# A change to a kernel

A Trainium2 kernel in raw Bass. Each change is traced through the code before it is run; then its result is given, and at the end why.

## The inputs

The reference program's inputs, by name, type and shape:

~~~text
x: float32 [32, 256, 128]
adj: float32 [32, 256, 256]
L0_gnn_W_t: float32 [128, 128]
L0_gnn_b_t: float32 [128]
L0_gnn_W_h: float32 [128, 128]
L0_gnn_theta: float32 [128, 128]
L1_gnn_eps: float32 [1]
L1_gnn_W1: float32 [128, 256]
L1_gnn_b1: float32 [256]
L1_gnn_W2: float32 [256, 128]
L1_gnn_b2: float32 [128]
L2_gnn_w_se: float32 [3, 128]
L2_gnn_b_se: float32 [3]
L2_gnn_conv1_w: float32 [128, 128, 1]
L2_gnn_bn1_g: float32 [128]
L2_gnn_bn1_b: float32 [128]
L2_gnn_bn1_m: float32 [128]
L2_gnn_bn1_v: float32 [128]
L2_gnn_conv2_w: float32 [128, 128, 17]
L2_gnn_bn2_g: float32 [128]
L2_gnn_bn2_b: float32 [128]
L2_gnn_bn2_m: float32 [128]
L2_gnn_bn2_v: float32 [128]
L2_gnn_w_msg: float32 [128, 128]
L2_gnn_b_msg: float32 [128]
L2_gnn_w_ih: float32 [384, 256]
L2_gnn_b_ih: float32 [384]
L2_gnn_w_hh: float32 [384, 128]
L2_gnn_b_hh: float32 [384]
L3_gnn_W_q: float32 [128, 128]
L3_gnn_W_k: float32 [128, 128]
L3_gnn_W_v: float32 [128, 128]
L3_gnn_W_e: float32 [8, 1]
L3_gnn_W_o: float32 [128, 128]
~~~

## The kernel

This version passes the check below. Parts that the changes do not touch are left out, as marked.

~~~python
from contextlib import ExitStack
import concourse.bass as bass
from concourse import mybir
F32 = mybir.dt.float32
F32R = mybir.dt.float32r
BF16 = mybir.dt.bfloat16
ALU = mybir.AluOpType
ACT = mybir.ActivationFunctionType
AX_X = mybir.AxisListType.X
P = 128
BATCH = 32
N = 256
D = 128
T = N // P
HEADS = 8
HD = D // HEADS
GH = 4
TAPS = 17
PAD = TAPS // 2
HALF = 64
# ... lines 21 to 28 stand in the diff
START, WIDTH, TOTAL = {}, {}, 0
# ... lines 30 to 35 stand in the diff
        def sb(name, shape, dt=F32):
            return ctx.enter_context(nc.sbuf_tensor(name, shape, dt))
        def sem(name):
            return ctx.enter_context(nc.semaphore(name))
        consts = sb("consts", [P, TOTAL])
# ... lines 41 to 46 stand in the diff
        ident16 = sb("ident16", [P, P], BF16)
        we_ident = sb("we_ident", [P, HEADS, P], F32R)
        bn_rstd = sb("bn_rstd", [P, 2])
        bn_scale = sb("bn_scale", [P, 2])
        bn_mean = sb("bn_mean", [P, 2])
        bn_bias = sb("bn_bias", [P, 2])
# ... lines 53 to 56 left out
        x_in = sb("x_in", [P, 2, T, D])
        xT_in = sb("xT_in", [P, 2, N])
        adj_in = sb("adj_in", [P, 2, T, N])
        adjT_in = sb("adjT_in", [P, 2, T, N])
        adjT_att = sb("adjT_att", [P, T * N])
        adj_round = sb("adj_round", [P, 2, T * N], F32R)
        mask = sb("mask", [P, 2, T * N], BF16)
        maskT = sb("maskT", [P, 2, T * N], BF16)
# ... lines 65 to 67 left out
        x_less1 = sb("x_less1", [P, T, D])
        hom_in = sb("hom_in", [P, T, D])
        gate_het = sb("gate_het", [P, T, 2 * D])
# ... lines 71 to 75 left out
        relu_part = sb("relu_part", [P, T, D])
# ... lines 77 to 81 left out
        x1 = sb("x1", [P, T, D])
        x1T = sb("x1T", [P, N])
        x1_b2 = sb("x1_b2", [P, T, D])
        hT = sb("hT", [P, N])
# ... lines 86 to 91 stand in the diff
        dist_l = sb("dist_l", [P, N])
        dist_r = sb("dist_r", [P, N])
        msg_pre = sb("msg_pre", [P, T, D])
        msg = sb("msg", [P, T, D])
        near = sb("near", [P, T * N])
# ... lines 97 to 103 stand in the diff
        r_hn = sb("r_hn", [P, N])
        n_pre = sb("n_pre", [P, N])
        nT = sb("nT", [P, N])
        x_less_n = sb("x_less_n", [P, N])
        z_part = sb("z_part", [P, N])
        n_plus_x = sb("n_plus_x", [P, N])
# ... lines 110 to 115 stand in the diff
        k_lo = sb("k_lo", [P, 2, N], F32R)
        kh_head = sb("kh_head", [P, HEADS, N], F32R)
        kl_head = sb("kl_head", [P, HEADS, N], F32R)
        v_one = sb("v_one", [P, T, HEADS, 32])
# ... lines 120 to 122 left out
        inv_sum = sb("inv_sum", [P, T * HEADS])
# ... lines 124 to 126 left out
        la, lb, lc = (ctx.enter_context(nc.psum_tensor(f"layer_bank{i}", [P, 512], F32)) for i in range(3))
        score = ctx.enter_context(nc.psum_tensor("score_banks", [P, 4, 512], F32))
        att = ctx.enter_context(nc.psum_tensor("att_bank", [P, 512], F32))
        products = """
            const_loaded conv2_loaded setup_dve setup_pool setup_chain pool_chain pool_passed sp_passed dve_passed
# ... lines 132 to 140 stand in the diff
        ready = {name: sem(f"{name}_ready") for name in products}
        y_ready = [sem(f"y{k}_ready") for k in range(4)]
        stats_ready = [sem(f"stats{k}_ready") for k in range(4)]
        moments_ready = [sem(f"moments{k}_ready") for k in range(4)]
# ... lines 145 to 147 left out
        def wait(eng, semaphore, count):
            if not isinstance(count, int) or count > 0:
                eng.wait_ge(semaphore, count)
# ... lines 151 to 205 left out
        def _(pool):
            links = [0]
            def link(instruction):
                links[0] += 1
                instruction.then_inc(ready["pool_chain"], 1)
                pool.wait_ge(ready["pool_chain"], links[0])
# ... lines 212 to 216 left out
            def layer_norm(k, n, n2):
                pool.wait_ge(moments_ready[k], n2)
                pool.nop().then_inc(ready["pool_passed"], 1)
                pool.tensor_scalar(var_eps[k][:], moments[k][:, :, 1], EPS, None, ALU.add).then_inc(var_eps_ready[k], 1)
                pool.wait_ge(var_eps_ready[k], n)
                pool.tensor_tensor(rstd[k][:], var_eps[k][:], minus_half[:], ALU.pow).then_inc(rstd_ready[k], 1)
            def body(s, buf, front, layers, attention, finish):
                f, n, m, e = count(pool, s + 2), count(pool, s + 1), count(pool, s), count(pool, s - 1)
                f2, n2, m2, e2 = count(pool, s * 2 + 4), count(pool, s * 2 + 2), count(pool, s * 2), count(pool, s * 2 - 2)
                if attention:
                    layer_norm(2, m, m2)
                if layers:
                    pool.wait_ge(ready["x1"], n2)
                    pool.tensor_tensor(x1_b2[:], x1[:], const("b2_row").rearrange("p (o d) -> p o d", o=1).broadcast_to([P, T, D]),
                                       ALU.add).then_inc(ready["x1_b2"], 1)
                if front:
                    pool.wait_ge(ready["deg"], f)
                    pool.nop().then_inc(ready["pool_passed"], 1)
                    pool.tensor_scalar(deg_eps[:], deg[:], 1e-6, None, ALU.add).then_inc(ready["deg_eps"], 1)
                    pool.wait_ge(ready["deg_eps"], f)
# ... lines 237 to 260 stand in the diff
                    pool.wait_ge(ready["nT"], n)
                    pool.tensor_tensor(n_plus_x[:], nT[:], x2T[:], ALU.add).then_inc(ready["n_plus_x"], 1)
            steps(pool, body)
        @block.scalar
        def _(act):
            act.wait_ge(ready["setup_dve"], 1)
            def body(s, buf, front, layers, attention, finish):
                f, n, m, e = count(act, s + 2), count(act, s + 1), count(act, s), count(act, s - 1)
                def high_of_head(h):
                    act.activation(kh_head[:, h], k_hi[:, h // GH].bitcast(F32), ACT.Copy,
                                   scale=const("head_rows", h % GH, 1)).then_inc(ready["kh_head"], 1)
                def exponentials(h, step=s):
                    act.wait_ge(ready["biased"], step * HEADS - (HEADS - 1 - h))
                    act.activation(weights[:, h % 3], weights[:, h % 3], ACT.Exp).then_inc(ready["weight"], 1)
                if layers:
                    act.wait_ge(ready["x1_pT"], n)
                    act.activation(x1T[:], la[:, 0:N], ACT.Copy).then_inc(ready["x1T"], 1)
                if finish:
                    exponentials(7, s - 1)
                if layers:
                    act.wait_ge(ready["hid_p"], n)
                    for k in range(2):
                        act.activation(hidT[:, k], lc[:, k * N:(k + 1) * N], ACT.Relu, bias=const("b1", k, 1)).then_inc(ready["hidT"], 1)
                if finish:
                    act.wait_ge(ready["pv"], s * HEADS - HEADS)
# ... lines 286 to 292 stand in the diff
                    act.activation(hom_in[:, 0], la[:, 0:D], ACT.Copy, scale=norm[:, 0:1]).then_inc(ready["hom_in"], 1)
                    act.wait_ge(ready["proj0"], s * 2 + 4)
                    act.activation(hom_in[:, 1], lc[:, 0:D], ACT.Copy, scale=norm[:, 1:2]).then_inc(ready["hom_in"], 1)
                if finish:
                    act.wait_ge(ready["o_pT"], e)
                    act.activation(oT_all[:], score[:, 2, 0:N], ACT.Copy).then_inc(ready["oT_all"], 1)
# ... lines 299 to 310 stand in the diff
                    act.wait_ge(ready["v_p"], m)
                    act.activation(v_one[:, :, :, 0:HD], att[:, 0:N].rearrange("p (t h d) -> p t h d", t=T, h=HEADS), ACT.Copy).then_inc(ready["v_one"], 1)
                    high_of_head(2)
                    high_of_head(3)
                if layers:
                    act.wait_ge(ready["conv1_p"], n)
                    for dst, name in ((c1_hi[:, PAD:PAD + N], "c1_hi"), (c1[:], "c1")):
                        act.activation(dst, lb[:, 0:N], ACT.Relu, bias=bn_bias[:, 0:1], scale=bn_scale[:, 0:1]).then_inc(ready[name], 1)
                    act.wait_ge(ready["se_p"], n)
                    act.activation(dist_r[32:64], lc[32:64, 0:N], ACT.Square, bias=const("bse")[32:64]).then_inc(ready["dist_act"], 1)
                    act.activation(dist_l[64:96], lc[64:96, 0:N], ACT.Square, bias=const("bse")[64:96]).then_inc(ready["dist_act"], 1)
                if attention:
                    for h in range(4, HEADS):
                        high_of_head(h)
                if front:
                    act.wait_ge(ready["gate_het"], s * 2 + 4)
                    act.activation(gate_tanh[:], gate_het[:, :, D:2 * D], ACT.Tanh, scale=0.5).then_inc(ready["gate_tanh"], 1)
# ... lines 328 to 333 stand in the diff
                    act.wait_ge(ready["max_pT"], m)
                    for g in range(2):
                        act.activation(q_shift[HALF:HALF + 32, g], att[HALF:HALF + 32, 0:N], ACT.Copy, scale=-1.0).then_inc(ready["shift"], 1)
                if front:
                    act.wait_ge(ready["mixed"], f)
                    act.activation(mixed_exp[:], mixed[:], ACT.Exp).then_inc(ready["mixed_exp"], 1)
                if attention:
                    exponentials(0)
                    exponentials(1)
# ... lines 343 to 351 stand in the diff
                if layers:
                    act.wait_ge(ready["r_p"], n)
                    act.activation(r_tanh[:], lc[:, 0:N], ACT.Tanh, bias=gate_bias[:, 0:1], scale=0.5).then_inc(ready["r_tanh"], 1)
                    act.wait_ge(ready["z_p"], n)
                    act.activation(z_tanh[:], la[:, 0:N], ACT.Tanh, bias=gate_bias[:, 1:2], scale=0.5).then_inc(ready["z_tanh"], 1)
                    act.wait_ge(ready["n_pre"], n)
                    act.activation(nT[:], n_pre[:], ACT.Tanh, bias=const("bih", 2, 1)).then_inc(ready["nT"], 1)
# ... lines 359 to 363 left out
        def _(dve):
            links = [0]
            def link(instruction):
                links[0] += 1
                instruction.then_inc(ready["setup_chain"], 1)
                dve.wait_ge(ready["setup_chain"], links[0])
# ... lines 370 to 374 left out
            link(dve.memset(v_one[:], 0.0))
            link(dve.memset(v_one[:, :, :, HD:HD + 1], 1.0))
            link(dve.memset(dist_l[32:64], -0.5))
            link(dve.memset(dist_r[64:96], -0.5))
            dve.wait_ge(ready["const_loaded"], 16)
            link(dve.tensor_copy(ident16[:], const("ident")))
            for h in range(HEADS):
                link(dve.tensor_scalar(we_ident[:, h], const("ident"), const("we", h, 1), None, ALU.mult))
                link(dve.tensor_scalar(kl_head[HALF:P, h], kl_head[HALF:P, h].bitcast(F32), const("shift_rows", h, 1)[HALF:P], None, ALU.add))
            dve.wait_ge(ready["setup_pool"], 2)
            for k, bn in enumerate(("bn1", "bn2")):
                link(dve.tensor_tensor(bn_scale[:, k:k + 1], bn_rstd[:, k:k + 1], const(bn, 0, 1), ALU.mult))
                link(dve.tensor_tensor(bn_mean[:, k:k + 1], const(bn, 2, 1), bn_scale[:, k:k + 1], ALU.mult))
                link(dve.tensor_tensor(bn_bias[:, k:k + 1], const(bn, 1, 1), bn_mean[:, k:k + 1], ALU.subtract))
# ... lines 389 to 394 stand in the diff
            dve.nop().then_inc(ready["setup_dve"], 1)
            def moments_of(k, n2, src):
                for t in range(T):
                    dve.bn_stats(stats[k][:, t], src(t)).then_inc(stats_ready[k], 1)
                dve.wait_ge(stats_ready[k], n2)
                dve.nop().then_inc(ready["dve_passed"], 1)
                for t in range(T):
                    dve.bn_aggr(moments[k][:, t], stats[k][:, t]).then_inc(moments_ready[k], 1)
            def normalise(k, n, n2, dst, src, name):
                dve.wait_ge(moments_ready[k], n2)
                dve.wait_ge(rstd_ready[k], n)
                for t in range(T):
                    dve.tensor_scalar(dst[:, t], src(t), moments[k][:, t, 0:1], rstd[k][:, t:t + 1],
                                      ALU.subtract, ALU.mult).then_inc(ready[name], 1)
            def body(s, buf, front, layers, attention, finish):
                f, n, m, e = count(dve, s + 2), count(dve, s + 1), count(dve, s), count(dve, s - 1)
                f2, n2, m2, e2 = count(dve, s * 2 + 4), count(dve, s * 2 + 2), count(dve, s * 2), count(dve, s * 2 - 2)
                heads = [s * HEADS - (HEADS - 1 - h) for h in range(HEADS)]
                def maximum(pair):
                    dve.wait_ge(ready["s1_p"], s * 4 - (3 - pair))
                    banks = score[:, 2 * (pair % 2):2 * (pair % 2) + 2].rearrange("p h (t j) -> p h t j", t=T)
                    dst = maxima[:, :, HALF + 2 * pair:HALF + 2 * pair + 2].rearrange("p t h -> p h t")
                    dve.tensor_reduce(dst, banks, AX_X, ALU.max).then_inc(ready["maxima"], 1)
# ... lines 418 to 427 stand in the diff
                    dve.wait_ge(ready["hom_in"], s * 2 + 3 + t)
                    dve.tensor_tensor(gate_het[:, t], bank[:, D:3 * D], const("het_bt_row"), ALU.add).then_inc(ready["gate_het"], 1)
                if layers:
                    dve.wait_ge(ready["agg1"], n)
# ... lines 432 to 451 stand in the diff
                    dve.reciprocal(inv_sum[:].rearrange("p (a o) -> p a o", o=1), by_head[:, :, HD:HD + 1]).then_inc(ready["inv_sum"], 1)
                    dve.wait_ge(ready["inv_sum"], e)
                    dve.tensor_tensor(o[:].rearrange("p t (h d) -> p (t h) d", d=HD), by_head[:, :, 0:HD],
                                      inv_sum[:].rearrange("p (a o) -> p a o", o=1).broadcast_to([P, T * HEADS, HD]), ALU.mult
                                      ).then_inc(ready["o"], 1)
                if front:
                    gate_and_het(0, la)
                if layers:
                    normalise(1, n, n2, x2, lambda t: y[1][:, t], "x2")
                if front:
                    gate_and_het(1, lc)
                if attention:
# ... lines 464 to 469 stand in the diff
                if finish:
                    dve.wait_ge(ready["wo_p"], e)
                    dve.tensor_tensor(y[3][:], score[:, 2, N:2 * N].rearrange("p (t d) -> p t d", t=T), x3[:, buf], ALU.add).then_inc(y_ready[3], 1)
                    dve.wait_ge(y_ready[3], e)
                    moments_of(3, e2, lambda t: y[3][:, t])
                if layers:
                    dve.wait_ge(ready["se_p"], n)
                    for dst in (dist_l, dist_r):
                        dve.tensor_scalar(dst[0:32], lc[0:32, 0:N], const("bse")[0:32], None, ALU.add).then_inc(ready["dist_dve"], 1)
                    dve.wait_ge(ready["msg_p"], n)
                    dve.tensor_tensor(msg_pre[:], la[:, 0:N].rearrange("p (t d) -> p t d", t=T),
                                      const("bmsg_row").rearrange("p (o d) -> p o d", o=1).broadcast_to([P, T, D]), ALU.add
                                      ).then_inc(ready["msg_pre"], 1)
# ... lines 483 to 490 left out
                    dve.tensor_tensor(c1_lo[:, PAD:PAD + N], c1[:], c1_hi[:, PAD:PAD + N].bitcast(F32), ALU.subtract).then_inc(ready["c1_lo"], 1)
# ... lines 492 to 497 left out
                if front:
                    dve.wait_ge(ready["agg0"], f)
                    dve.wait_ge(ready["gate_het"], f2)
                    for t in range(T):
                        dve.scalar_tensor_tensor(out=hom_het[:, t], in0=att[:, t * D:(t + 1) * D], scalar=norm[:, t:t + 1], in1=gate_het[:, t, 0:D],
                                                 op0=ALU.mult, op1=ALU.subtract).then_inc(ready["hom_het"], 1)
                if attention:
                    maximum(3)
                if front:
                    dve.wait_ge(ready["hom_het"], f2)
                    dve.wait_ge(ready["gate_tanh"], f)
                    dve.scalar_tensor_tensor(out=gated[:], in0=gate_tanh[:], scalar=1.0, in1=hom_het[:], op0=ALU.add,
                                             op1=ALU.mult).then_inc(ready["gated"], 1)
                if attention:
                    for h in range(4, HEADS):
                        low_of_head(h)
                if front:
                    dve.wait_ge(ready["gated"], f)
# ... lines 516 to 521 stand in the diff
                    dve.wait_ge(ready["adjT_att"], s * 16)
                    bias(0)
                    bias(1)
                if front:
                    dve.wait_ge(ready["mixed"], f)
                    dve.wait_ge(ready["x_less1"], f)
                    dve.scalar_tensor_tensor(out=relu_part[:], in0=mixed[:], scalar=0.0, in1=x_less1[:], op0=ALU.max,
                                             op1=ALU.add).then_inc(ready["relu_part"], 1)
                if attention:
                    bias(2)
                if layers:
                    dve.wait_ge(ready["conv2_p"], n)
                    dve.scalar_tensor_tensor(out=conv_sum[:], in0=lb[:, 0:N], scalar=bn_scale[:, 1:2], in1=x2T[:], op0=ALU.mult,
                                             op1=ALU.add).then_inc(ready["conv_sum"], 1)
                if front:
                    dve.wait_ge(ready["relu_part"], f)
                    dve.wait_ge(ready["mixed_exp"], f)
                    dve.scalar_tensor_tensor(out=y[0][:], in0=mixed_exp[:], scalar=1.0, in1=relu_part[:], op0=ALU.min,
# ... lines 540 to 548 stand in the diff
                    dve.wait_ge(ready["gn_p"], n)
                    dve.tensor_scalar(hn_half[:], lb[:, N:2 * N], const("bhh", 2, 1), 0.5, ALU.add, ALU.mult).then_inc(ready["hn_half"], 1)
                if front:
                    normalise(0, f, f2, x1, lambda t: y[0][:, t], "x1")
                if layers:
                    dve.wait_ge(ready["hn_half"], n)
                    dve.wait_ge(ready["r_tanh"], n)
                    dve.scalar_tensor_tensor(out=r_hn[:], in0=r_tanh[:], scalar=1.0, in1=hn_half[:], op0=ALU.add,
                                             op1=ALU.mult).then_inc(ready["r_hn"], 1)
                    dve.wait_ge(ready["r_hn"], n)
                    dve.tensor_tensor(n_pre[:], lb[:, 0:N], r_hn[:], ALU.add).then_inc(ready["n_pre"], 1)
                if attention:
                    bias(5)
                if layers:
                    dve.wait_ge(ready["nT"], n)
                    dve.tensor_tensor(x_less_n[:], x2T[:], nT[:], ALU.subtract).then_inc(ready["x_less_n"], 1)
                    dve.wait_ge(ready["x_less_n"], n)
                    dve.wait_ge(ready["z_tanh"], n)
                    dve.scalar_tensor_tensor(out=z_part[:], in0=z_tanh[:], scalar=1.0, in1=x_less_n[:], op0=ALU.add,
                                             op1=ALU.mult).then_inc(ready["z_part"], 1)
                if attention:
                    bias(6)
                if layers:
                    dve.wait_ge(ready["z_part"], n)
# ... lines 573 to 580 stand in the diff
            pe.wait_ge(ready["setup_dve"], 1)
            def turn(dst, src, name):
                for t in range(T):
                    last = pe.transpose(dst[:, t * P:(t + 1) * P], src(t), const("ident"))
                last.then_inc(ready[name], 1)
            def body(s, buf, front, layers, attention, finish):
                f, n, m, e = count(pe, s + 2), count(pe, s + 1), count(pe, s), count(pe, s - 1)
                n2 = count(pe, s * 2 + 2)
                heads = [s * HEADS - (HEADS - 1 - h) for h in range(HEADS)]
                def scores_for_maxima(pair):
                    for h in (2 * pair, 2 * pair + 1):
                        bank = score[:, h % 4]
                        pe.matmul(bank, ident16[:], mask[:, 1 - buf], start=True, stop=False)
                        pe.matmul(bank, we_ident[:, h], adj_round[:, 1 - buf], start=False, stop=False)
                        pe.wait_ge(ready["kh_head"], heads[h])
                        for t in range(T):
# ... lines 597 to 608 stand in the diff
                        last = pe.matmul(cols, kl_head[:, h, t * P:(t + 1) * P], q_shift[:, h // GH], start=False, stop=t == T - 1)
                    last.then_inc(ready["s2_p"], 1)
                def weigh(h, step=s):
                    pe.wait_ge(ready["weight"], step * HEADS - (HEADS - 1 - h))
                    rows = 32 * (h % GH)
                    for t in range(T):
                        last = pe.matmul(att[rows:rows + 32, (h // GH) * N:(h // GH + 1) * N], v_one[:, t, h],
                                         weights[:, h % 3, t * N:(t + 1) * N], start=t == 0, stop=t == T - 1)
                    last.then_inc(ready["pv"], 1)
                def project(t, bank):
                    pe.matmul(bank[:, 0:3 * D], xT_in[:, 1 - buf, t * P:(t + 1) * P], const("w0"), start=True, stop=True
                              ).then_inc(ready["proj0"], 1)
                def conv2_pass(w, c, first=False, final=False):
                    for k in range(TAPS):
                        last = pe.matmul(lb[:, 0:N], w[:, k * D:(k + 1) * D], c[:, k:k + N],
                                         start=first and k == 0, stop=final and k == TAPS - 1)
                    if final:
# ... lines 626 to 637 stand in the diff
                        pe.wait_ge(ready["z_tanh"], m)
                        pe.wait_ge(ready["n_pre"], m)
                    turn(la, lambda t: x1[:, t], "x1_pT")
                    for k in range(T):
# ... lines 642 to 653 stand in the diff
                        last = pe.matmul(lc[:, k * N:(k + 1) * N], const("w1", k * P, P), hT[:], start=True, stop=True)
                    last.then_inc(ready["hid_p"], 1)
                if front:
# ... lines 657 to 662 stand in the diff
                    for t in range(T):
                        for k in range(2):
                            last = pe.matmul(lb[:, t * D:(t + 1) * D], hidT[:, k, t * P:(t + 1) * P], const("w2", k * D, D),
                                             start=k == 0, stop=k == 1)
                    last.then_inc(ready["out1_p"], 1)
                if finish:
                    pe.wait_ge(ready["oT"], e)
                    for t in range(T):
                        for g in range(2):
                            last = pe.transpose(score[:, 1, (2 * t + g) * P:(2 * t + g + 1) * P], oT[:, g, t * P:(t + 1) * P], const("ident"))
# ... lines 673 to 687 stand in the diff
                    pe.wait_ge(ready["oT_all"], e)
# ... lines 689 to 710 stand in the diff
                    pe.wait_ge(ready["k_lo"], m)
                    scores_for_maxima(0)
                    if finish:
                        pe.wait_ge(y_ready[3], e)
                    scores_for_maxima(1)
                if layers:
                    pe.wait_ge(ready["c1_hi"], n)
                    pe.wait_ge(ready["c1"], n)
                    conv2_pass(conv2_hi, c1_hi, first=True)
# ... lines 720 to 722 left out
                if front:
# ... lines 724 to 726 left out
                    for t in range(T):
                        for k in range(T):
                            last = pe.matmul(att[:, t * D:(t + 1) * D], adjT_in[:, 1 - buf, k, t * P:(t + 1) * P], hom_in[:, k],
                                             start=k == 0, stop=k == T - 1)
                    last.then_inc(ready["agg0"], 1)
                if layers:
                    pe.wait_ge(ready["dist_dve"], n2)
                    pe.wait_ge(ready["dist_act"], n2)
                    for t in range(T):
                        last = pe.matmul(lc[:, t * N:(t + 1) * N], dist_l[0:96, t * P:(t + 1) * P], dist_r[0:96], start=True, stop=True)
# ... lines 737 to 750 left out
                if attention:
                    pe.wait_ge(ready["shift"], s * 2)
                    pe.wait_ge(ready["q_copy"], m)
                    scores(0)
                    scores(1)
                    scores(2)
                if layers:
                    pe.wait_ge(ready["msg"], n)
                    pe.wait_ge(ready["nearT"], n)
                    for k in range(T):
                        last = pe.matmul(la[:, 0:N], msg[:, k], nearT[:, k * N:(k + 1) * N], start=k == 0, stop=k == T - 1)
                    last.then_inc(ready["nmp_p"], 1)
                if attention:
                    weigh(0)
                    scores(3)
                    weigh(1)
# ... lines 767 to 787 stand in the diff
    import numpy as np
    import concourse.bacc as bacc
    from concourse.bass_utils import run_bass_kernel_spmd
    a = {name: np.asarray(v) for name, v in inputs.items()}
# ... lines 792 to 796 left out
    wse = np.zeros((D, P), w_se.dtype)
    bse = np.zeros((P, 1), b_se.dtype)
    for start in (0, 32, 64):
        wse[:, start:start + 3] = w_se.T
# ... lines 801 to 810 left out
    parts = {
        "w0": np.concatenate([a["L0_gnn_theta"], a["L0_gnn_W_h"], a["L0_gnn_W_t"]], 1),
        "w1": a["L1_gnn_W1"],
        "w2": tiles(a["L1_gnn_W2"]),
        "conv1": a["L2_gnn_conv1_w"][:, :, 0].T,
        "wmsg": a["L2_gnn_w_msg"].T,
        "wih": tiles(a["L2_gnn_w_ih"].T),
# ... lines 818 to 852 left out
~~~

## The check

Each version is built for the chip and then run in the instruction-level simulator with its race detector on. The run must end, and the outputs must be finite and agree with the reference within bounds. A version can fail by a data race, a semaphore race, a deadlock, NaN or inf, wrong values, a read of memory that it has not written, or a refusal by the build. The simulator fills memory that was never written with NaN and refuses most reads of bytes that still belong to an earlier tile. The race detector takes semaphore waits and drains, with what follows from them, as order. Queue order serves between TensorE's matmuls and transposes, except in the row-tile case below; on another engine it does not order a compute instruction's write after an earlier compute instruction's read, whatever the distance. It also counts as data races, when nothing orders them, two engines on one PSUM bank and 32-partition quadrant, reads included; two matmuls from different row tiles of one tiling mode into one bank and quadrant; and two Pool instructions in which different Q7 cores both read or both write the same 16 partitions, the cores being counted from each operand's start partition. A wait on an engine's compute instruction covers its earlier compute instructions. Most reads of SBUF or PSUM bytes last written under another tensor's name are refused, padding included.

## Change 1, to the kernel above

~~~diff
--- before.py
+++ after.py
@@ -21,8 +21,9 @@
 EPS = 1e-5
 MASKED = -1e9
 PARTS = [
-    ("w0", 3 * D), ("w1", 2 * D), ("w2", 2 * D), ("conv1", D), ("wmsg", D), ("wih", 6 * D), ("whh", 3 * D),
-    ("wq", 2 * P), ("wk", 2 * P), ("wv", D), ("wo", D), ("wse", P), ("het_bt_row", 2 * D), ("b2_row", D), ("bmsg_row", D),
+    ("conv1", D), ("wih", 6 * D), ("whh", 3 * D), ("wse", P), ("wq", 2 * P), ("wk", 2 * P),
+    ("w0", 3 * D), ("w1", 2 * D), ("w2", 2 * D), ("wmsg", D),
+    ("wv", D), ("wo", D), ("het_bt_row", 2 * D), ("b2_row", D), ("bmsg_row", D),
     ("we", HEADS), ("ident", P), ("head_rows", GH), ("shift_rows", HEADS), ("eps", 1), ("b1", 2),
     ("bn1", 4), ("bn2", 4), ("bih", 3), ("bhh", 3), ("bse", 1),
 ]
@@ -30,6 +31,7 @@
 for _name, _width in PARTS:
     START[_name], WIDTH[_name] = TOTAL, _width
     TOTAL += _width
+SPLIT = START["w0"]
 def gnn_stack_kernel(nc, x, xT, adj, adjT, packed, conv2, out):
     ctx = ExitStack()
     with ctx:
@@ -41,6 +43,14 @@
         def const(name, lo=0, width=None):
             start = START[name] + lo
             return consts[:, start:start + (WIDTH[name] - lo if width is None else width)]
+        w_hi = sb("w_hi", [P, SPLIT], F32R)
+        w_lo = sb("w_lo", [P, SPLIT], F32R)
+        def product(pe, dst, name, lo, parts, start=True, stop=True):
+            hi, low = parts
+            cols = slice(START[name] + lo, START[name] + lo + P)
+            pe.matmul(dst, w_hi[:, cols], hi[:], start=start, stop=False)
+            pe.matmul(dst, w_lo[:, cols], hi[:], start=False, stop=False)
+            return pe.matmul(dst, w_hi[:, cols], low[:], start=False, stop=stop)
         conv2_w = sb("conv2_w", [P, TAPS * D])
         conv2_hi = sb("conv2_hi", [P, TAPS * D], F32R)
         conv2_lo = sb("conv2_lo", [P, TAPS * D], F32R)
@@ -86,6 +96,7 @@
         hidT = sb("hidT", [P, 2, N])
         x2 = sb("x2", [P, T, D])
         x2T = sb("x2T", [P, N])
+        x2T_hi, x2T_lo = sb("x2T_hi", [P, N], F32R), sb("x2T_lo", [P, N], F32R)
         c1 = sb("c1", [P, N])
         c1_hi = sb("c1_hi", [P, N + 2 * PAD], F32R)
         c1_lo = sb("c1_lo", [P, N + 2 * PAD], F32R)
@@ -97,7 +108,8 @@
         nearT = sb("nearT", [P, T * N])
         conv_sum = sb("conv_sum", [P, N])
         convT = sb("convT", [P, N])
-        nmpT = sb("nmpT", [P, N])
+        convT_hi, convT_lo = sb("convT_hi", [P, N], F32R), sb("convT_lo", [P, N], F32R)
+        nmpT_hi, nmpT_lo = sb("nmpT_hi", [P, N], F32R), sb("nmpT_lo", [P, N], F32R)
         r_tanh = sb("r_tanh", [P, N])
         z_tanh = sb("z_tanh", [P, N])
         hn_half = sb("hn_half", [P, N])
@@ -110,6 +122,7 @@
         y2T = sb("y2T", [P, N])
         x3 = sb("x3", [P, 2, T, D])
         x3T = sb("x3T", [P, N])
+        x3T_hi, x3T_lo = sb("x3T_hi", [P, N], F32R), sb("x3T_lo", [P, N], F32R)
         q_hilo = sb("q_hilo", [P, 2, N], F32R)
         q_shift = sb("q_shift", [P, 2, N], F32R)
         k_hi = sb("k_hi", [P, 2, N], F32R)
@@ -132,9 +145,9 @@
             loaded adjT_att stored
             deg deg_eps norm x_less1 proj0 hom_in gate_het gate_tanh agg0 hom_het gated mixed mixed_exp relu_part
             x1 x1_pT x1T agg1 hT hid_p hidT out1_p x1_b2
-            x2 x2_pT x2T conv1_p c1_hi c1 c1_lo se_p dist_dve dist_act msg_p msg_pre msg dist_p near nearT
-            conv2_p conv_sum convT nmp_p nmpT r_p z_p r_tanh z_tanh gn_p hn_half r_hn n_pre nT x_less_n z_part n_plus_x
-            y2T y2_p x3 x3_pT x3T
+            x2 x2_pT x2T_hi x2T x2T_lo conv1_p c1_hi c1 c1_lo se_p dist_dve dist_act msg_p msg_pre msg dist_p near nearT
+            conv2_p conv_sum convT_hi convT convT_lo nmp_p nmpT_hi nmpT_lo r_p z_p r_tanh z_tanh gn_p hn_half r_hn n_pre nT x_less_n z_part n_plus_x
+            y2T y2_p x3 x3_pT x3T_hi x3T x3T_lo
             q_p q_hi q_lo q_copy k_p k_hi k_lo kh_head kl_head v_p v_one masks s1_p maxima max_pT shift
             s2_p biased weight pv oT o_p inv_sum o o_pT oT_all wo_p result
         """.split()
@@ -237,24 +250,8 @@
                     pool.tensor_tensor(norm[:], deg_eps[:], minus_half[:], ALU.pow).then_inc(ready["norm"], 1)
                 if layers:
                     layer_norm(1, n, n2)
-                if layers:
-                    pool.tensor_scalar(mask[:, buf], adj_in[:, buf].rearrange("p t m -> p (t m)"), 0.0, MASKED,
-                                       ALU.is_equal, ALU.mult).then_inc(ready["masks"], 1)
                 if finish:
                     layer_norm(3, e, e2)
-                if layers:
-                    pool.tensor_scalar(maskT[:, buf], adjT_in[:, buf].rearrange("p t m -> p (t m)"), 0.0, MASKED,
-                                       ALU.is_equal, ALU.mult).then_inc(ready["masks"], 1)
-                    pool.wait_ge(ready["msg_pre"], n)
-                    pool.nop().then_inc(ready["pool_passed"], 1)
-                    pool.tensor_scalar(msg[:], msg_pre[:], 0.0, None, ALU.max).then_inc(ready["msg"], 1)
-                if front:
-                    wait(pool, ready["relu_part"], n)
-                    pool.nop().then_inc(ready["pool_passed"], 1)
-                    pool.tensor_scalar(x_less1[:], x_in[:, 1 - buf], -1.0, None, ALU.add).then_inc(ready["x_less1"], 1)
-                if layers:
-                    pool.tensor_scalar(adj_round[:, buf], adj_in[:, buf].rearrange("p t m -> p (t m)"), 1.0, None,
-                                       ALU.mult).then_inc(ready["masks"], 1)
                 if front:
                     layer_norm(0, f, f2)
                 if layers:
@@ -286,7 +283,8 @@
                     act.activation(oT[:], att[:].rearrange("p (g n) -> p g n", g=2), ACT.Copy).then_inc(ready["oT"], 1)
                 if attention:
                     act.wait_ge(ready["x3_pT"], m)
-                    act.activation(x3T[:], score[:, 3, 0:N], ACT.Copy).then_inc(ready["x3T"], 1)
+                    act.activation(x3T[:], score[:, 0, 0:N], ACT.Copy).then_inc(ready["x3T"], 1)
+                    act.activation(x3T_hi[:], score[:, 0, 0:N], ACT.Copy).then_inc(ready["x3T_hi"], 1)
                 if front:
                     act.wait_ge(ready["norm"], f)
                     act.wait_ge(ready["proj0"], s * 2 + 3)
@@ -299,12 +297,13 @@
                 if attention:
                     act.wait_ge(ready["q_p"], m)
                     act.activation(q_hilo[:], score[:, 0].rearrange("p (g n) -> p g n", g=2), ACT.Copy, scale=HD ** -0.5).then_inc(ready["q_hi"], 1)
+                if layers:
+                    act.wait_ge(ready["x2_pT"], n)
+                    act.activation(x2T_hi[:], la[:, 0:N], ACT.Copy).then_inc(ready["x2T_hi"], 1)
+                    act.activation(x2T[:], la[:, 0:N], ACT.Copy).then_inc(ready["x2T"], 1)
+                if attention:
                     act.wait_ge(ready["k_p"], m)
                     act.activation(k_hi[:], score[:, 1].rearrange("p (g n) -> p g n", g=2), ACT.Copy).then_inc(ready["k_hi"], 1)
-                if layers:
-                    act.wait_ge(ready["x2_pT"], n)
-                    act.activation(x2T[:], la[:, 0:N], ACT.Copy).then_inc(ready["x2T"], 1)
-                if attention:
                     act.wait_ge(ready["k_hi"], m)
                     high_of_head(0)
                     high_of_head(1)
@@ -328,6 +327,13 @@
                 if attention:
                     act.activation(q_shift[0:HALF], q_hilo[0:HALF].bitcast(F32), ACT.Copy).then_inc(ready["q_copy"], 1)
                 if layers:
+                    act.wait_ge(ready["msg_pre"], n)
+                    act.activation(msg[:], msg_pre[:], ACT.Relu).then_inc(ready["msg"], 1)
+                    act.activation(adj_round[:, buf], adj_in[:, buf].rearrange("p t m -> p (t m)"), ACT.Copy).then_inc(ready["masks"], 1)
+                if front:
+                    wait(act, ready["relu_part"], n)
+                    act.activation(x_less1[:], x_in[:, 1 - buf], ACT.Copy, bias=-1.0).then_inc(ready["x_less1"], 1)
+                if layers:
                     act.wait_ge(ready["dist_p"], n)
                     act.activation(near[:], lc[:], ACT.Exp, scale=2.0).then_inc(ready["near"], 1)
                 if attention:
@@ -343,9 +349,10 @@
                     exponentials(2)
                 if layers:
                     act.wait_ge(ready["conv_sum"], n)
+                    act.activation(convT_hi[:], conv_sum[:], ACT.Relu, bias=bn_bias[:, 1:2]).then_inc(ready["convT_hi"], 1)
                     act.activation(convT[:], conv_sum[:], ACT.Relu, bias=bn_bias[:, 1:2]).then_inc(ready["convT"], 1)
                     act.wait_ge(ready["nmp_p"], n)
-                    act.activation(nmpT[:], la[:, 0:N], ACT.Copy).then_inc(ready["nmpT"], 1)
+                    act.activation(nmpT_hi[:], la[:, 0:N], ACT.Copy).then_inc(ready["nmpT_hi"], 1)
                 if attention:
                     exponentials(3)
                     exponentials(4)
@@ -389,6 +396,8 @@
             link(dve.tensor_tensor(gate_sum[:], const("bih", 0, 2), const("bhh", 0, 2), ALU.add))
             link(dve.tensor_scalar(gate_bias[:], gate_sum[:], 0.5, None, ALU.mult))
             link(dve.tensor_scalar(one_eps[:], const("eps"), 1.0, None, ALU.add))
+            link(dve.tensor_copy(w_hi[:], consts[:, 0:SPLIT]))
+            link(dve.tensor_tensor(w_lo[:], consts[:, 0:SPLIT], w_hi[:].bitcast(F32), ALU.subtract))
             dve.wait_ge(ready["conv2_loaded"], 16)
             link(dve.tensor_copy(conv2_hi[:], conv2_w[:]))
             link(dve.tensor_tensor(conv2_lo[:], conv2_w[:], conv2_hi[:].bitcast(F32), ALU.subtract))
@@ -418,10 +427,10 @@
                 def low_of_head(h):
                     dve.tensor_scalar(kl_head[0:HALF, h], k_lo[0:HALF, h // GH].bitcast(F32),
                                       const("head_rows", h % GH, 1)[0:HALF], None, ALU.mult).then_inc(ready["kl_head"], 1)
-                def bias(h):
-                    dve.wait_ge(ready["s2_p"], heads[h])
+                def bias(h, step=s):
+                    dve.wait_ge(ready["s2_p"], step * HEADS - (HEADS - 1 - h))
                     if h >= 3:
-                        dve.wait_ge(ready["pv"], heads[h - 3])
+                        dve.wait_ge(ready["pv"], step * HEADS - (HEADS - 1 - (h - 3)))
                     dve.scalar_tensor_tensor(out=weights[:, h % 3], in0=adjT_att[:], scalar=const("we", h, 1), in1=score[:, h % 4],
                                              op0=ALU.mult, op1=ALU.add).then_inc(ready["biased"], 1)
                 def gate_and_het(t, bank):
@@ -432,20 +441,26 @@
                     dve.wait_ge(ready["x1T"], n)
                     dve.scalar_tensor_tensor(out=hT[:], in0=x1T[:], scalar=one_eps[:], in1=lb[:, 0:N], op0=ALU.mult,
                                              op1=ALU.add).then_inc(ready["hT"], 1)
+                if finish:
+                    bias(7, s - 1)
                 if attention:
                     dve.wait_ge(ready["y2_p"], m)
-                    moments_of(2, m2, lambda t: score[:, 3, t * D:(t + 1) * D])
+                    moments_of(2, m2, lambda t: score[:, 0, t * D:(t + 1) * D])
                 if front:
                     dve.wait_ge(ready["loaded"], s * 64 + 128)
                     dve.tensor_reduce(deg[:], adj_in[:, 1 - buf], AX_X, ALU.add).then_inc(ready["deg"], 1)
                 if attention:
-                    normalise(2, m, m2, x3[:, 1 - buf], lambda t: score[:, 3, t * D:(t + 1) * D], "x3")
+                    normalise(2, m, m2, x3[:, 1 - buf], lambda t: score[:, 0, t * D:(t + 1) * D], "x3")
                 if layers:
                     dve.wait_ge(ready["out1_p"], n)
                     dve.wait_ge(ready["x1_b2"], n)
                     dve.tensor_tensor(y[1][:], lb[:, 0:N].rearrange("p (t d) -> p t d", t=T), x1_b2[:], ALU.add).then_inc(y_ready[1], 1)
                     dve.wait_ge(y_ready[1], n)
                     moments_of(1, n2, lambda t: y[1][:, t])
+                if attention:
+                    dve.wait_ge(ready["x3T"], m)
+                    dve.wait_ge(ready["x3T_hi"], m)
+                    dve.tensor_tensor(x3T_lo[:], x3T[:], x3T_hi[:].bitcast(F32), ALU.subtract).then_inc(ready["x3T_lo"], 1)
                 if finish:
                     dve.wait_ge(ready["o_p"], e)
                     by_head = score[:, 1].rearrange("p (a c) -> p a c", c=32)
@@ -464,6 +479,11 @@
                     dve.wait_ge(ready["q_hi"], m)
                     dve.scalar_tensor_tensor(out=q_hilo[HALF:P], in0=score[HALF:P, 0].rearrange("p (g n) -> p g n", g=2), scalar=HD ** -0.5,
                                              in1=q_hilo[HALF:P].bitcast(F32), op0=ALU.mult, op1=ALU.subtract).then_inc(ready["q_lo"], 1)
+                if layers:
+                    dve.wait_ge(ready["x2T"], n)
+                    dve.wait_ge(ready["x2T_hi"], n)
+                    dve.tensor_tensor(x2T_lo[:], x2T[:], x2T_hi[:].bitcast(F32), ALU.subtract).then_inc(ready["x2T_lo"], 1)
+                if attention:
                     dve.wait_ge(ready["k_hi"], m)
                     dve.tensor_tensor(k_lo[0:HALF], score[0:HALF, 1].rearrange("p (g n) -> p g n", g=2), k_hi[0:HALF].bitcast(F32),
                                       ALU.subtract).then_inc(ready["k_lo"], 1)
@@ -516,6 +536,10 @@
                     dve.scalar_tensor_tensor(out=mixed[:], in0=gated[:], scalar=0.5, in1=gate_het[:, :, 0:D], op0=ALU.mult,
                                              op1=ALU.add).then_inc(ready["mixed"], 1)
                 if layers:
+                    dve.tensor_scalar(mask[:, buf], adj_in[:, buf].rearrange("p t m -> p (t m)"), 0.0, MASKED,
+                                      ALU.is_equal, ALU.mult).then_inc(ready["masks"], 1)
+                    dve.tensor_scalar(maskT[:, buf], adjT_in[:, buf].rearrange("p t m -> p (t m)"), 0.0, MASKED,
+                                      ALU.is_equal, ALU.mult).then_inc(ready["masks"], 1)
                     dve.wait_ge(ready["near"], n)
                     dve.tensor_tensor(nearT[:], near[:], adjT_in[:, buf].rearrange("p t n -> p (t n)"), ALU.mult).then_inc(ready["nearT"], 1)
                 if attention:
@@ -540,9 +564,16 @@
                                              op1=ALU.add).then_inc(y_ready[0], 1)
                 if attention:
                     bias(3)
+                if layers:
+                    dve.wait_ge(ready["convT"], n)
+                    dve.wait_ge(ready["convT_hi"], n)
+                    dve.tensor_tensor(convT_lo[:], convT[:], convT_hi[:].bitcast(F32), ALU.subtract).then_inc(ready["convT_lo"], 1)
                 if front:
                     dve.wait_ge(y_ready[0], f)
                     moments_of(0, f2, lambda t: y[0][:, t])
+                if layers:
+                    dve.wait_ge(ready["nmpT_hi"], n)
+                    dve.tensor_tensor(nmpT_lo[:], la[:, 0:N], nmpT_hi[:].bitcast(F32), ALU.subtract).then_inc(ready["nmpT_lo"], 1)
                 if attention:
                     bias(4)
                 if layers:
@@ -573,8 +604,6 @@
                     dve.wait_ge(ready["n_plus_x"], n)
                     dve.scalar_tensor_tensor(out=y2T[:], in0=z_part[:], scalar=0.5, in1=n_plus_x[:], op0=ALU.mult,
                                              op1=ALU.add).then_inc(ready["y2T"], 1)
-                if attention:
-                    bias(7)
             steps(dve, body)
         @block.tensor
         def _(pe):
@@ -597,12 +626,12 @@
                             last = pe.matmul(bank[:, t * N:(t + 1) * N], q_hilo[:, h // GH, t * P:(t + 1) * P], kh_head[:, h],
                                              start=False, stop=t == T - 1)
                     last.then_inc(ready["s1_p"], 1)
-                def scores(h):
+                def scores(h, step=s, graph_buf=1 - buf):
                     if h >= 4:
-                        pe.wait_ge(ready["biased"], heads[h - 4])
+                        pe.wait_ge(ready["biased"], step * HEADS - (HEADS - 1 - (h - 4)))
                     bank = score[:, h % 4]
-                    pe.matmul(bank, ident16[:], maskT[:, 1 - buf], start=True, stop=False)
-                    pe.wait_ge(ready["kl_head"], heads[h])
+                    pe.matmul(bank, ident16[:], maskT[:, graph_buf], start=True, stop=False)
+                    pe.wait_ge(ready["kl_head"], step * HEADS - (HEADS - 1 - h))
                     for t in range(T):
                         cols = bank[:, t * N:(t + 1) * N]
                         pe.matmul(cols, kh_head[:, h, t * P:(t + 1) * P], q_hilo[:, h // GH], start=False, stop=False)
@@ -626,12 +655,8 @@
                         last.then_inc(ready["conv2_p"], 1)
                 def project_heads(dst, w, name):
                     for g in range(2):
-                        last = pe.matmul(dst[:, g * N:(g + 1) * N], const(w, g * P, P), x3T[:], start=True, stop=True)
+                        last = product(pe, dst[:, g * N:(g + 1) * N], w, g * P, (x3T_hi, x3T_lo))
                     last.then_inc(ready[name], 1)
-                def gate(g, dst, name):
-                    pe.matmul(dst, const("whh", g * D, D), x2T[:], start=True, stop=False)
-                    pe.matmul(dst, const("wih", 3 * D + g * D, D), nmpT[:], start=False, stop=False)
-                    pe.matmul(dst, const("wih", g * D, D), convT[:], start=False, stop=True).then_inc(ready[name], 1)
                 if layers:
                     pe.wait_ge(ready["x1"], n2)
                     if attention:
@@ -642,12 +667,12 @@
                         last = pe.matmul(lb[:, 0:N], x1[:, k], adjT_in[:, buf, k], start=k == 0, stop=k == T - 1)
                     last.then_inc(ready["agg1"], 1)
                 if finish:
-                    weigh(6, s - 1)
+                    scores(7, s - 1, buf)
                 if attention:
                     pe.wait_ge(ready["y2T"], m)
                     if finish:
-                        pe.wait_ge(ready["biased"], s * HEADS - HEADS)
-                    turn(score[:, 3], lambda t: y2T[:, t * P:(t + 1) * P], "y2_p")
+                        pe.wait_ge(ready["biased"], s * HEADS - HEADS - 3)
+                    turn(score[:, 0], lambda t: y2T[:, t * P:(t + 1) * P], "y2_p")
                 if layers:
                     pe.wait_ge(ready["hT"], n)
                     for k in range(2):
@@ -657,6 +682,7 @@
                     pe.wait_ge(ready["loaded"], s * 64 + 128)
                     project(0, la)
                 if finish:
+                    weigh(6, s - 1)
                     weigh(7, s - 1)
                 if layers:
                     pe.wait_ge(ready["hidT"], n2)
@@ -673,15 +699,24 @@
                     last.then_inc(ready["o_p"], 1)
                 if attention:
                     pe.wait_ge(ready["x3"], s * 2)
-                    turn(score[:, 3], lambda t: x3[:, 1 - buf, t], "x3_pT")
+                    turn(score[:, 0], lambda t: x3[:, 1 - buf, t], "x3_pT")
                 if front:
                     project(1, lc)
                 if attention:
                     pe.wait_ge(ready["x3T"], m)
+                    for t in range(T):
+                        last = pe.matmul(att[:, t * D:(t + 1) * D], x3T[:, t * P:(t + 1) * P], const("wv"), start=True, stop=True)
+                    last.then_inc(ready["v_p"], 1)
+                    pe.wait_ge(ready["x3T_lo"], m)
                     project_heads(score[:, 0], "wq", "q_p")
                 if finish:
                     pe.wait_ge(ready["o"], e)
                     turn(score[:, 2], lambda t: o[:, t], "o_pT")
+                if front:
+                    pe.wait_ge(ready["gate_het"], s * 2 + 3)
+                if layers:
+                    pe.wait_ge(ready["x2"], n2)
+                    turn(la, lambda t: x2[:, t], "x2_pT")
                 if attention:
                     project_heads(score[:, 1], "wk", "k_p")
                 if finish:
@@ -689,22 +724,16 @@
                     for t in range(T):
                         last = pe.matmul(score[:, 2, N + t * D:N + (t + 1) * D], oT_all[:, t * P:(t + 1) * P], const("wo"), start=True, stop=True)
                     last.then_inc(ready["wo_p"], 1)
-                if front:
-                    pe.wait_ge(ready["gate_het"], s * 2 + 4)
-                if layers:
-                    pe.wait_ge(ready["x2"], n2)
-                    turn(la, lambda t: x2[:, t], "x2_pT")
-                if attention:
-                    for t in range(T):
-                        last = pe.matmul(att[:, t * D:(t + 1) * D], x3T[:, t * P:(t + 1) * P], const("wv"), start=True, stop=True)
-                    last.then_inc(ready["v_p"], 1)
                 if layers:
                     pe.wait_ge(ready["x2T"], n)
-                    pe.matmul(lb[:, 0:N], const("conv1"), x2T[:], start=True, stop=True).then_inc(ready["conv1_p"], 1)
-                    pe.matmul(lc[:, 0:N], const("wse"), x2T[:], start=True, stop=True).then_inc(ready["se_p"], 1)
                     for t in range(T):
                         last = pe.matmul(la[:, t * D:(t + 1) * D], x2T[:, t * P:(t + 1) * P], const("wmsg"), start=True, stop=True)
                     last.then_inc(ready["msg_p"], 1)
+                    if front:
+                        pe.wait_ge(ready["gate_het"], s * 2 + 4)
+                    pe.wait_ge(ready["x2T_lo"], n)
+                    product(pe, lb[:, 0:N], "conv1", 0, (x2T_hi, x2T_lo)).then_inc(ready["conv1_p"], 1)
+                    product(pe, lc[:, 0:N], "wse", 0, (x2T_hi, x2T_lo)).then_inc(ready["se_p"], 1)
                 if attention:
                     pe.wait_ge(ready["masks"], s * 3)
                     pe.wait_ge(ready["q_lo"], m)
@@ -767,21 +796,25 @@
                     scores(4)
                     weigh(2)
                 if layers:
-                    pe.wait_ge(ready["nmpT"], n)
-                    pe.wait_ge(ready["convT"], n)
-                    pe.matmul(lb[:, N:2 * N], const("whh", 2 * D, D), x2T[:], start=True, stop=True)
-                    pe.matmul(lb[:, 0:N], const("wih", 5 * D, D), nmpT[:], start=True, stop=False)
-                    pe.matmul(lb[:, 0:N], const("wih", 2 * D, D), convT[:], start=False, stop=True).then_inc(ready["gn_p"], 1)
-                    gate(0, lc[:, 0:N], "r_p")
+                    pe.wait_ge(ready["conv_sum"], n)
+                    product(pe, lb[:, N:2 * N], "whh", 2 * D, (x2T_hi, x2T_lo))
+                    product(pe, lc[:, 0:N], "whh", 0, (x2T_hi, x2T_lo), stop=False)
+                    pe.wait_ge(ready["convT_lo"], n)
+                    product(pe, lb[:, 0:N], "wih", 2 * D, (convT_hi, convT_lo), stop=False)
+                    product(pe, lc[:, 0:N], "wih", 0, (convT_hi, convT_lo), start=False, stop=False)
+                    pe.wait_ge(ready["nmpT_lo"], n)
+                    product(pe, lb[:, 0:N], "wih", 5 * D, (nmpT_hi, nmpT_lo), start=False).then_inc(ready["gn_p"], 1)
+                    product(pe, lc[:, 0:N], "wih", 3 * D, (nmpT_hi, nmpT_lo), start=False).then_inc(ready["r_p"], 1)
                 if attention:
                     scores(5)
                     weigh(3)
                 if layers:
-                    gate(1, la[:, 0:N], "z_p")
+                    product(pe, la[:, 0:N], "whh", D, (x2T_hi, x2T_lo), stop=False)
+                    product(pe, la[:, 0:N], "wih", D, (convT_hi, convT_lo), start=False, stop=False)
+                    product(pe, la[:, 0:N], "wih", 4 * D, (nmpT_hi, nmpT_lo), start=False).then_inc(ready["z_p"], 1)
                 if attention:
                     weigh(4)
                     scores(6)
-                    scores(7)
                     weigh(5)
             steps(pe, body)
 def kernel(**inputs):
~~~

### Trace

1. Hunks in order.
 - PARTS reordered: `conv1, wih, whh, wse, wq, wk` come first, and `SPLIT = START["w0"]`.
 - `w_hi`, `w_lo` and `product` are added; new pairs `x2T_hi/lo`, `convT_hi/lo`, `nmpT_hi/lo` (replacing `nmpT`), `x3T_hi/lo`, and semaphores to match.
 - Pool loses `mask`, `maskT`, `msg`, `x_less1`, `adj_round` and two `pool_passed` nops.
 - ACT gains `msg`, `adj_round`, `x_less1` and the hi copies; x3T is read from bank 0; x2T precedes `k_hi`.
 - DVE gains the weight split, the lo residuals and the masks; `bias(7)` moves into the next step's `finish`.
 - PE: `scores(7)` is deferred, `y2T`/`x3` turns use `score[:, 0]`, `weigh(6)`, `v_p` and `x2_pT` move, gates become products.

2. Weight columns. SPLIT = 128+768+384+128+256+256 = 1920. `product` slices 128 columns at `START[name]+lo`; the largest is wk with lo 128, ending at 1920. Old gates paired `whh g*D`, `wih g*D` with convT and `wih 3D+g*D` with nmpT. The new ones give r: 0, 0, 3D; z: D, D, 4D; n: 2D, 2D, 5D. All agree. Packing on the host, and whether it follows PARTS by name, is in left-out lines. DVE writes `w_hi` and `w_lo` with `link` after `const_loaded`, and PE waits `setup_dve`.

3. Accuracy and accumulation. Three products drop only lo·lo. Are flags sound when groups share a bank? `lb[:, N:2N]` finishes before `lb[:, 0:N]` starts, and clearing bits does not alter finished data. `lc[:, 0:N]` opens with whh 0 and nothing else starts in lc before its `stop`. The la group is contiguous. In `project_heads`, g=0 is done before g=1 starts. The Trainium skill's PSUM page says a `first_mm` clears bits over the bank, not data, so these hold.

4. Deferred head 7. `scores(7, s - 1, buf)` reads `maskT[:, buf]`; at step s-1 the attention buffer was `1 - buf(s-1)` = `buf(s)`, the same one. With s=3: kl_head wait is 2*8-0=16, biased wait is 16-4=12, which is `bias(3)`, the previous reader of bank 3. Its operands `q_hilo`, `kh_head[7]`, `kl_head[7]` and `q_shift` are rewritten only after `q_p` or later PE signals; `q_p` follows scores(7) on PE, and a wait on it covers that earlier matmul. DVE rewrites `maskT[:, buf]` only after `bias(7, s - 1)` waited `s2_p`.

5. `bias(7, s-1)` uses weights slot 1, whose reader `weigh(4)` is waited through `pv` (step*8-3). Its `adjT_att` is a single buffer now read one step later. The load's wait is in left-out lines; the printed code shows only `dve.wait_ge(ready["adjT_att"], s * 16)` before `bias(0)`. A wait on `biased` there would still serve. Nothing printed contradicts it.

6. Cycle around head 7? PE: x1_pT, agg1, scores(7), y2_p, hid_p, project(0), weigh(6), weigh(7). ACT: x1T, then `exponentials(7)`, then hid_p. DVE: hT, then bias(7). hT needs x1T and agg1, both earlier; bias(7) needs scores(7) and pv 4; exponentials(7) needs bias(7); weigh(7) needs that. No one waits backwards.

7. Bank 0 reuse. `turn(score[:, 0], ...)` waits biased (s-1)*8-3, which is `bias(4)`, bank 0's last reader. x3's turn waits `x3`, after DVE's moments and normalise reads. ACT reads x3T and x3T_hi; PE waits `x3T_lo`, which DVE issues only after both, before writing q_p. Before o_p writes bank 1, weigh(6) and weigh(7) have waited on exponentials, hence on bias(5) to (7), so banks 1 to 3 are free. `scores_for_maxima(1)` waits `y_ready[3]`.

8. `v_p` moved up: att was last read by oT, and PE waits `oT` before o_p. ACT's v_one read is unchanged; the later wait guarding att before agg0 is partly left out, as before.

9. la and lc. x2_pT now waits `gate_het` s*2+3, the la half; hom_in 0 is covered since gate_het 0 waited for it. lc gets `s * 2 + 4` before se_p. msg_p into la waits x2T, issued after x2T_hi on ACT, so both la reads are covered. lb for conv1 was read by y[1], and PE waited `x2`. nmpT_lo reads la, and PE waits it before the z product.

10. Cycle in the middle? ACT: oT_all, q_hilo, x2T_hi, x2T, k_hi. PE: q_p, o_pT, x2_pT, k_p, wait oT_all, wo_p. DVE: x3T_lo, o, gate 0, x2, gate 1, q_lo, x2T_lo, k_lo, then y3. gate 0 needs hom_in, which ACT issues before oT_all; hom_in 1 needs project(1), issued before q_p. Open nowhere. In the tail: conv_sum, then convT after exponentials(2) (bias 2 is earlier), then nmpT_hi; DVE's bias(3) needs pv 0 and s2_p 3, already issued; bias(4) follows nmpT_lo and needs only pv 1. PE reaches the products after weigh(2).

11. Does `masks` have a semaphore race, since ACT adds 1 and DVE 2 per step? PE waits 3s in step s. Could step s increments stand in for missing ones of s-1? ACT's adj_round(s) waits `msg_pre` n, which DVE issues after its s-1 masks. DVE's masks(s) follow the wait on `x2T` n, which ACT issues after adj_round(s-1). So 3s is met only by all of the first 3s increments, though which comes last is free. The set is fixed; a detector that objects to two incrementing engines as such would still object.

12. Write-after-read of moved producers. adj_round[:, buf] was read by PE in step s-1 scores for maxima; ACT waited max_pT of that step. `mask` likewise through s1_p in DVE. msg was read by nmp_p, which ACT waited. x_less1 has `wait(act, ready["relu_part"], n)`; its x_in load is covered by norm, which follows deg and DVE's `loaded` wait. x2T's Pool reader n_plus_x precedes y2T, on which x2 follows in DVE. msg_pre's reader on ACT is followed by near and nearT, which DVE waits.

13. Removed Pool work and its waits: var_eps, deg_eps and norm reuse are covered by DVE signals that follow their readers (deg of step s comes after the last step's hom_het). The count of `pool_passed` falls; no printed line waits on it.

14. Legality. ACT Copy with `bias=-1.0` is immediate; the ScalarE page allows immediate scale and bias. msg by Relu equals max with 0. New subtractions have at most one PSUM input, and SBUF inputs start at partition 0. Growth is about 22 KiB and the full total cannot be formed; visible tensors leave wide room.

15. Forecast. No printed line gives a fault. Riskiest is `masks` fed by two engines, closed by ACT's `msg_pre` wait and DVE's `x2T` wait; next is adjT_att's later reader, whose load wait is unprinted. A pass is expected; failing that, a semaphore race is the likelier report.

Verdict before the run: it passes the check (chance of passing: 72 in 100).

### Result

The version passed the check.

## Why change 1 passed

A near version deadlocked:

~~~text
DeadlockException: Deadlock detected!
simulate(): machine quiescent with 20 timeline(s) still parked — deadlock:
  core 0 I-1142: parked on SemWait { wait: SyncWait { sync_type: semaphore, id: 144, ant_name: Some("se_p_ready"), wait_mode: sem_ge_imm, wait_value: Some(1), wait_reg: None }, receive_overhead_ns: 7 }
  core 0 I-2189: parked on SemWait { wait: SyncWait { sync_type: semaphore, id: 141, ant_name: Some("c1_hi_ready"), wait_mode: sem_ge_imm, wait_value: Some(1), wait_reg: None }, receive_overhead_ns: 12 }
[cut]
~~~

From that version to this one:

~~~diff
--- before.py
+++ after.py
@@ -725,4 +725,5 @@
                         last = pe.matmul(score[:, 2, N + t * D:N + (t + 1) * D], oT_all[:, t * P:(t + 1) * P], const("wo"), start=True, stop=True)
                     last.then_inc(ready["wo_p"], 1)
+                if layers:
                     pe.wait_ge(ready["x2T"], n)
                     for t in range(T):
~~~

The version passes. A place where it could break is the guard on the regrouped PE block after `wo_p`. There `if layers:` encloses `pe.wait_ge(ready["x2T"], n)`, the `msg_p` matmuls and the products that increment `conv1_p` and `se_p`.

The near version lacks that line, so by Python indentation the block joins `if finish:`. PE then issues it only in trips with `finish`, while ACT and DVE wait on its results under `layers`. The deciding rule is in the code: a producer must be issued in every trip whose consumers wait for that trip's count of it.

The message fits. `se_p_ready` is parked at `wait_value: Some(1)`, and with `n` from `s + 1` that is likely the first `layers` trip, s = 0, before any `finish` (`steps` and `count` are not printed). `c1_hi_ready` at 1 matches `pe.wait_ge(ready["c1_hi"], n)`: ACT writes `c1_hi` only after `conv1_p`, which was never issued. The message lists semaphores, not the missing matmul, but the one differing line accounts for both.

Other risks close too. Bank 0 reuse waits for `biased` at `s * HEADS - HEADS - 3`, head 4 of the earlier step. `nmpT_lo` gates the overwrite of `la`.

On a chip. No chip run of this version is shown, and a pass in the simulator leaves that open.

The trace in hindsight. Steps 6 and 10 decided it: they order PE, ACT and DVE around the moved blocks without a cycle. They take each block's guard for granted and never test the `if layers:` after `wo_p`, which the near version lost.

Step 10, "needs only pv 1": `bias(4)` also waits on `s2_p` for head 4; `scores(4)` stands before the products, so no cycle follows. Step 12, "near and nearT, which DVE waits": DVE waits on `near` and itself writes `nearT`.

The result settles, for the simulator, the doubts over `masks` from two engines and the later `adjT_att` reader. Steps 2, 5 and 8 rested partly on left-out lines.

To carry over. When matmul blocks are moved between conditional sections of a pipelined body, check that each block is issued in every trip that waits for that trip's count on its semaphores, and run by hand the first trips, where some guards are false.
